# A change to a kernel

A Trainium2 kernel in raw Bass. Each change is traced through the code before it is run; then its result is given, and at the end why.

## The inputs

From the reference program:

~~~python
kernel_name = 'mk_conv_attn_hybrid_d4_conv_nhwc96_r4_de6c17'
~~~

The reference program's inputs, by name, type and shape:

~~~text
x: float32 [32, 56, 56, 24]
L0_conv_ln1_g: float32 [24]
L0_conv_ln1_b: float32 [24]
L0_conv_wq: float32 [24, 24]
L0_conv_wk: float32 [24, 24]
L0_conv_wv: float32 [24, 24]
L0_conv_wo: float32 [24, 24]
L0_conv_bo: float32 [24]
L0_conv_w1: float32 [24, 96]
L0_conv_b1: float32 [96]
L0_conv_w2: float32 [96, 24]
L0_conv_b2: float32 [24]
L0_conv_ln2_g: float32 [24]
L0_conv_ln2_b: float32 [24]
L1_conv_ln_w: float32 [24]
L1_conv_ln_b: float32 [24]
L1_conv_w_in: float32 [24, 96]
L1_conv_b_in: float32 [96]
L1_conv_conv_w: float32 [3, 3, 48, 24]
L1_conv_conv_b: float32 [24]
L2_attn_w1: float32 [48, 24]
L2_attn_bn1_gamma: float32 [48]
L2_attn_bn1_beta: float32 [48]
L2_attn_bn1_mean: float32 [48]
L2_attn_bn1_var: float32 [48]
L2_attn_r: float32 [48, 48]
L2_attn_i: float32 [48, 48]
L2_attn_rb: float32 [48]
L2_attn_ib: float32 [48]
L2_attn_w2: float32 [24, 48]
L2_attn_bn2_gamma: float32 [24]
L2_attn_bn2_beta: float32 [24]
L2_attn_bn2_mean: float32 [24]
L2_attn_bn2_var: float32 [24]
L2_ffn_W1: float32 [96, 24]
L2_ffn_b1: float32 [96]
L2_ffn_W2: float32 [24, 96]
L2_ffn_b2: float32 [24]
L3_attn_w1: float32 [48, 24]
L3_attn_bn1_gamma: float32 [48]
L3_attn_bn1_beta: float32 [48]
L3_attn_bn1_mean: float32 [48]
L3_attn_bn1_var: float32 [48]
L3_attn_r: float32 [48, 48]
L3_attn_i: float32 [48, 48]
L3_attn_rb: float32 [48]
L3_attn_ib: float32 [48]
L3_attn_w2: float32 [24, 48]
L3_attn_bn2_gamma: float32 [24]
L3_attn_bn2_beta: float32 [24]
L3_attn_bn2_mean: float32 [24]
L3_attn_bn2_var: float32 [24]
L3_ffn_W1: float32 [96, 24]
L3_ffn_b1: float32 [96]
L3_ffn_W2: float32 [24, 96]
L3_ffn_b2: float32 [24]
~~~

## The kernel

This version passes the check below. Parts that the changes do not touch are left out, as marked.

~~~python
import numpy as np
from contextlib import ExitStack
import concourse.bass as bass
from concourse import mybir
from concourse.alu_op_type import AluOpType as ALU
F32 = mybir.dt.float32
F16 = mybir.dt.float16
F8 = mybir.dt.float8e5
ACT = mybir.ActivationFunctionType
AX = mybir.AxisListType
B, HW, C = 32, 56, 24
NTOK = HW * HW
QI = 4
NQ = B // QI
RW = 32
WS, SHIFT, NH, DH = 7, 3, 3, 8
L = WS * WS
NW = HW // WS
TW = NW * L
HID = 96
HC = HID // RW
CI = 48
TR = 8
TT = TR * HW
NT = HW // TR
EPS = 1e-5
BIG = 1e30
LOOK = 2
PAIR = 2 * CI
UP = 12
VW = DH + 1
HEADS_OF = [(0, 1), (2, 0), (1, 2)]
PADW = HW + 2
KEEP = [("center", 128), ("variance", 128), ("istack", L), ("ident", 2 * L), ("qmask", 2),
        ("hmask", 3), ("half", 2), ("vmask", 2 * VW), ("wo", 128), ("w2", HC * 128),
        ("bo", 1), ("b2", 1), ("cb", 1), ("f1", 2 * HW), ("f3", 2 * HW),
        ("R0", PAIR), ("R1", PAIR), ("E0", 8 * PAIR), ("E1", 8 * PAIR)]
NBN = 2 * (QI * CI + 2 * RW + 1)
RAW = [("d1", 128), ("d2", 128), ("wq", 128), ("wk", 128), ("wv", 3 * QI * 2 * VW), ("w1", HC * 128),
       ("win", CI), ("d3", RW), ("conv", 9 * RW), ("m28", QI * CI), ("block", QI),
# ... lines 41 to 44 left out
def offsets(table):
    at, out = 0, {}
    for name, n in table:
        out[name] = (at, n)
        at += n
    return out, at
KEEP_AT, KEEP_N = offsets(KEEP)
RAW_AT, RAW_N = offsets(RAW)
LN_WIN1, LN_WIN2, LN_CONV = 0, 1, 2
def LN_MIX(l):
    return 3 + 2 * l
def LN_FFN(l):
    return 4 + 2 * l
CONV_SLOTS = NT + 1
FFN_SLOTS = NT + 3
def _tile_order():
    order = [(w, i) for w in (LN_WIN1, LN_WIN2) for i in range(NW)] + [(LN_CONV, 0), (LN_CONV, 1)]
    for s in range(CONV_SLOTS):
        order += [(w, i) for w, i in ((LN_CONV, s + 2), (LN_MIX(0), s - 1)) if 0 <= i < NT]
    for l in range(2):
        for s in range(FFN_SLOTS):
            if s < NT:
                order.append((LN_FFN(l), s))
            if l == 0 and 0 <= s - 2 < NT:
                order.append((LN_MIX(1), s - 2))
    return order
LN_ORDER = _tile_order()
LN_N = len(LN_ORDER)
LN_AT = {t: k for k, t in enumerate(LN_ORDER)}
N_DOUBLED = NW + 2 * NT
def center_bank(k):
    which, i = LN_ORDER[k]
    if which <= LN_WIN2:
        return 4 + i % 4
    if which == LN_CONV:
        return i % 2
    return {LN_MIX(0): 4, LN_MIX(1): 1}.get(which, 0)
def variance_bank(k):
    which, i = LN_ORDER[k]
    if which <= LN_CONV:
        return 2 + i % 2
    return {LN_MIX(0): 5, LN_MIX(1): 3}.get(which, 2)
def user_before(bank, k):
    same = [j for j in range(k) if bank(j) == bank(k)]
    return same[-1] if same else None
MLP_ORDER = [NW - 1] + list(range(NW - 1))
def rows_needed(i):
    return min((TR * i + TR - 1 - SHIFT) // WS, NW - 2) + 2
ST_H, ST_F1, ST_F2, ST_I1, ST_I2 = range(5)
ST_STEPS = [HW // 4, PAIR // 8, HW // 4, PAIR // 8, HW // 8]
PAIR_STEPS = sum(ST_STEPS)
LAYER_STEPS = 2 * PAIR_STEPS + NT
def step_of(l, g, stage, j=0):
    if stage is None:
        return l * LAYER_STEPS + 2 * PAIR_STEPS + j
    return l * LAYER_STEPS + g * PAIR_STEPS + sum(ST_STEPS[:stage]) + j
def on_scalar(n):
    n %= LAYER_STEPS
    if n >= 2 * PAIR_STEPS:
        return False
    n %= PAIR_STEPS
    return n >= ST_STEPS[0] and n % 2 == 0
def scalar_fills(n):
    return sum(on_scalar(i) for i in range(n))
def vector_fills(n):
    return n - scalar_fills(n)
FILLS = 2 * LAYER_STEPS
SC_FILLS, VE_FILLS = scalar_fills(FILLS), vector_fills(FILLS)
def build_kernel(nc, x, keep, raw, g2, g4, out, nq=NQ):
    ctx = ExitStack()
    with ctx:
        def sb(name, shape, dt=F32):
            return ctx.enter_context(nc.sbuf_tensor(name, shape, dt))
        def sem(name):
            return ctx.enter_context(nc.semaphore(name))
# ... lines 120 to 123 left out
        xs = sb("xs", [128, NTOK])
        xh = sb("xh", [128, 2 * NTOK])
        act_bias = sb("act_bias", [128, 2])
        sq = sb("sq", [128, 2, TT])
# ... lines 128 to 142 left out
        area_h = sb("area_h", [128, 64 * PAIR])
        area_t = sb("area_t", [128, HW * PAIR])
        area_z = sb("area_z", [112, PAIR, 64])
        area_y = sb("area_y", [128, NTOK])
        ps = ctx.enter_context(nc.psum_tensor("ps", [128, 8, 512], F32))
        def K(name):
            at, n = KEEP_AT[name]
            return keep_sb[:, at:at + n]
        def R(name):
            at, n = RAW_AT[name]
            return xh[:, at:at + n]
        xhf = xh[:, 0:NTOK]
        xh2w = xh[:, :].rearrange("p (w d n) -> p w d n", d=2, n=L)
        xh2c = xh[:, :].rearrange("p (w d h) -> p w d h", d=2, h=HW)
        def part(area, at, *shape):
            n = int(np.prod(shape))
            v = area[:, at:at + n]
            if len(shape) == 2:
                v = v.rearrange("p (a b) -> p a b", b=shape[1])
            if len(shape) == 3:
                v = v.rearrange("p (a b c) -> p a b c", b=shape[1], c=shape[2])
            return v, at + n
        at = 0
        qbd, at = part(area_h, at, 2, NW, 2 * L)
        km, at = part(area_h, at, 2, NW, NH * L)
        vbd, at = part(area_h, at, 2, UP, QI * 2 * VW)
        at = 0
        sx, at = part(area_t, at, 2, 6 * L)
        pr, at = part(area_t, at, 2, 6 * L)
        pt, at = part(area_t, at, 3, 6 * L)
        ot, at = part(area_t, at, 2, TW)
        mx, at = part(area_t, at, 2, 6)
        rec, at = part(area_t, at, 3 * NW)
        rm, at = part(area_t, at, 2, 3 * NW)
        hid, _ = part(area_y, 0, 2, HC, TW)
        pad = area_t[:, 0:PADW * PADW].rearrange("p (h w) -> p h w", w=PADW)
        en, at = part(area_t, PADW * PADW, TT)
        ln1, at = part(area_t, at, TT)
        sg, at = part(area_t, at, TT)
        yc, at = part(area_t, at, TT)
        assert at <= HW * PAIR
        h1 = area_h[:, :].rearrange("p (w s) -> p w s", s=PAIR)
        vv = area_h[:, 0:PAIR * HW].rearrange("p (s n) -> p s n", n=HW)
        tt = area_t[:, :].rearrange("p (k s) -> p k s", s=PAIR)
        yy = [area_y[:, :], area_t[:, 0:NTOK]]
        xq8 = area_h[:, 0:NTOK // 4].bitcast(F8)
        at = NTOK // 4
# ... lines 190 to 198 left out
        assert at + TT // 2 <= HW * PAIR
        loaded = sem("weights_loaded")
        x_loaded = sem("x_loaded")
        stored = sem("quad_stored")
        su_pe, su_ve, su_sc = sem("setup_product"), sem("setup_vector"), sem("setup_root")
        centered, squared, var_made, logged, root, normed = (
            sem("centered"), sem("squared"), sem("variance_made"), sem("variance_logged"),
            sem("inverse_deviation"), sem("tile_normed"))
        q_made, k_made, v_made = sem("q_made"), sem("k_made"), sem("v_made")
        q_kept, k_kept, v_kept = sem("q_kept"), sem("k_kept"), sem("v_kept")
        scored, maxed, shifted, exped = (sem("scores_made"), sem("row_max"), sem("scores_shifted"),
                                         sem("probs_ready"))
        turned, turn_kept, weighed = sem("probs_turned"), sem("turned_probs_kept"), sem("values_weighed")
        inv_sum, inv_split, out_normed = sem("sum_inverted"), sem("inverse_split"), sem("out_normed")
        out_half, out_kept, projected, attended = (
            sem("pair_out_turned"), sem("turned_out_kept"), sem("projected"), sem("attention_added"))
        up_made, geglu, down_made, mlp_added, reordered = (
            sem("mlp_up"), sem("gelu_done"), sem("mlp_down"), sem("mlp_added"), sem("tile_reordered"))
        border, conved, neg_exped, log1ped, sigmoided, silued, conv_added = (
            sem("border_zeroed"), sem("conv_made"), sem("conv_negative_exp"), sem("conv_log"),
            sem("conv_sigmoid"), sem("silu_done"), sem("conv_added"))
        doubled = sem("tile_doubled")
        extra, filled, sc_kept, ve_kept = (
            sem("bias_columns_copied"), sem("mixer_filled"), sem("mixer_kept_by_scalar"),
            sem("mixer_kept_by_vector"))
        f_up, f_half, f_relu, f_hid, f_down, f_out, f_bias, ffn_added = (
            sem("ffn_up"), sem("ffn_up_half"), sem("ffn_relu"), sem("ffn_hidden"), sem("ffn_down"),
            sem("ffn_down_half"), sem("ffn_biased"), sem("ffn_added"))
        passed_pe, passed_ve, passed_gp = sem("pe_passed"), sem("vector_passed"), sem("gpsimd_passed")
        N_WIN, N_SETUP_VE = 27, 31
        block = ctx.enter_context(nc.Block())
        @block.sync
        def _(sp):
            sp.dma_start(keep_sb[:, :], keep).then_inc(loaded, 16)
            sp.dma_start(xh[:, 0:RAW_N], raw).then_inc(loaded, 16)
            sp.dma_start(g2_sb[:, :, :], g2).then_inc(loaded, 16)
            sp.dma_start(g4_sb[:, :, :], g4).then_inc(loaded, 16)
            sp.sem_inc(stored, 1)
            def load(q):
                sp.dma_start(xw[:, :], x[bass.ds(q, 1), :, :].rearrange("a p n -> (a p) n")
                             ).then_inc(x_loaded, 16)
            def store(q):
                sp.wait_ge(ffn_added, q * 2 * NT + 2 * NT)
                for j in range(QI):
                    sp.dma_start(out[bass.ds(q, 1), C * j:C * j + C, :].rearrange("a p n -> (a p) n"),
                                 xs[RW * j:RW * j + C, :]).then_inc(stored, 16)
# ... lines 245 to 312 left out
        def _(act):
            act.wait_ge(su_ve, 1)
            act.activation(R("var"), R("var"), ACT.Sqrt).then_inc(su_sc, 1)
            def square(q, which, i):
                k = LN_AT[which, i]
                w = TW if which <= LN_WIN2 else TT
                act.wait_ge(centered, q * LN_N + k + 1)
                if k >= 2:
                    act.wait_ge(var_made, q * LN_N + k - 1)
                act.activation(sq[:, k % 2, 0:w], ps[:, center_bank(k), 0:w], ACT.Square
                               ).then_inc(squared, 1)
            def invert(q, which, i):
                k = LN_AT[which, i]
                w = TW if which <= LN_WIN2 else TT
                act.wait_ge(var_made, q * LN_N + k + 1)
                act.activation(lv[:, k % 2, 0:w], ps[:, variance_bank(k), 0:w], ACT.Ln
                               ).then_inc(logged, 1)
                if k >= 2:
                    act.wait_ge(normed, q * LN_N + k - 1)
                act.wait_ge(logged, q * LN_N + k + 1)
                act.activation(rs[:, k % 2, 0:w], lv[:, k % 2, 0:w], ACT.Exp, scale=-0.5
                               ).then_inc(root, 1)
            def norm(q, which):
                for i in range(NW + 1):
                    if i < NW:
                        square(q, which, i)
                    if i >= 1:
                        invert(q, which, i - 1)
            def keep_q(q, t):
                act.wait_ge(q_made, q * NW + t + 1)
                if t >= 2:
                    act.wait_ge(scored, q * 64 + 8 * t - 8)
                for b in range(2):
                    ins = act.activation(qbd[:, t % 2, :, L * b:L * b + L],
                                         ps[:, 0, 0:TW].rearrange("p (w n) -> p w n", n=L), ACT.Copy, scale=K("qmask")[:, b:b + 1])
                ins.then_inc(q_kept, 1)
            def window_attention(q):
                keep_q(q, 0)
                for s in range(-LOOK, 64 + 5):
                    if s % 8 == 4 and s // 8 + 1 < NW:
                        keep_q(q, s // 8 + 1)
                    k = s + 1
                    if 0 <= k < 64:
                        act.wait_ge(shifted, q * 64 + k + 1)
                        if k >= 2:
                            act.wait_ge(turned, q * 64 + k - 1)
                        act.activation(pr[0:98, k % 2, :], sx[0:98, k % 2, :], ACT.Exp
                                       ).then_inc(exped, 1)
                    k = s
                    if 0 <= k < 64:
                        act.wait_ge(turned, q * 64 + k + 1)
                        if k >= 3:
                            act.wait_ge(weighed, q * 64 + k - 2)
                        act.activation(pt[0:98, k % 3, :], ps[0:98, 5 + k % 2, 0:6 * L], ACT.Copy
                                       ).then_inc(turn_kept, 1)
                    if s >= 10 and (s - 3) % 8 == 7:
                        t = (s - 3) // 8
                        act.wait_ge(out_half, q * 16 + 2 * t + 2)
                        act.activation(ot[:, t % 2, :], ps[:, 1, 0:TW], ACT.Copy
                                       ).then_inc(out_kept, 1)
            def mlp(q):
                for i in range(NW):
                    for m in range(HC):
                        act.wait_ge(up_made, q * HC * NW + HC * i + m + 1)
                        if m == 0 and i >= 2:
                            act.wait_ge(down_made, q * NW + i - 1)
                        act.activation(hid[:, i % 2, m, :], ps[:, 3 * (i % 2) + m, 0:TW], ACT.Gelu
                                       ).then_inc(geglu, 1)
            def conv(q):
# ... lines 382 to 386 left out
                for s in range(CONV_SLOTS):
# ... lines 388 to 393 left out
                    if s < NT:
                        k = q * NT + s
                        act.wait_ge(conved, k + 1)
                        act.activation(en, ps[:, 6 + s % 2, 0:TT], ACT.Exp, scale=-1.0,
                                       bias=act_bias[:, 0:1]).then_inc(neg_exped, 1)
                        act.wait_ge(neg_exped, k + 1)
# ... lines 400 to 402 left out
                        act.wait_ge(log1ped, k + 1)
                        act.activation(sg, ln1, ACT.Exp, scale=-1.0).then_inc(sigmoided, 1)
                    if s >= 1:
                        invert(q, LN_MIX(0), s - 1)
            def mixer(q, l):
                for g in range(2):
                    for st in range(1, 5):
                        for j in range(ST_STEPS[st]):
                            n = step_of(l, g, st, j)
                            if on_scalar(n):
                                act.wait_ge(filled, q * FILLS + n + 1)
                                dst, src = mixer_move(g, st, j, n)
                                act.activation(dst, src, ACT.Relu if st == ST_F2 else ACT.Copy
                                               ).then_inc(sc_kept, 1)
            def ffn(q, l):
# ... lines 418 to 452 left out
        def _(ve):
            n_su = [0]
            def su(ins):
                n_su[0] += 1
                ins.then_inc(su_ve, 1)
                ve.wait_ge(su_ve, n_su[0])
# ... lines 459 to 462 left out
            su(ve.tensor_tensor(R("gamma"), R("gamma"), R("var"), ALU.mult))
            su(ve.tensor_tensor(R("mean"), R("mean"), R("gamma"), ALU.mult))
            su(ve.tensor_tensor(R("beta"), R("beta"), R("mean"), ALU.subtract))
            for l in range(2):
                a, b = l * QI * CI, (l + 1) * QI * CI
                su(ve.tensor_tensor(R("mean")[:, a:b], R("m28"), R("beta")[:, a:b], ALU.mult))
                su(ve.tensor_tensor(R("var")[:, a:b], R(f"mix1_{l}"), R("gamma")[:, a:b], ALU.mult))
                su(ve.tensor_tensor(mix1[:, l, :], R("var")[:, a:b], R("mean")[:, a:b], ALU.add))
                a = 2 * QI * CI + l * 2 * RW
                su(ve.tensor_tensor(mix2[:, l, :], R(f"mix2_{l}")[0:PAIR, :],
                                    R("gamma")[0:PAIR, a:a + 2 * RW], ALU.mult))
                su(ve.tensor_copy(ffn1[:, l, :, :].rearrange("p m n -> p (m n)"), R(f"ffn1_{l}"),
                                  saturate=False))
                su(ve.tensor_copy(ffn2[:, l, :, :].rearrange("p m n -> p (m n)"), R(f"ffn2_{l}"),
                                  saturate=False))
            su(ve.tensor_copy(bn_bias[:, :], R("beta")[:, NBN - 2:NBN]))
            su(ve.tensor_scalar(act_bias[:, 0:1], K("cb"), -1.0, None, ALU.mult))
            su(ve.tensor_scalar(act_bias[:, 1:2], K("cb"), 0.0, 1.0, ALU.mult, ALU.add))
            su(ve.tensor_copy(fb8[:, :], R("fb"), saturate=False))
            su(ve.tensor_copy(fb[:, :], fb8[:, :]))
            ve.wait_ge(su_pe, 5)
            su(ve.tensor_scalar(wq[:, :], ps[:, 0, 0:128], float(DH) ** -0.5, None, ALU.mult))
            su(ve.tensor_copy(wk[:, :], ps[:, 1, 0:128]))
            su(ve.tensor_copy(wv[:, :, :], ps[:, 2, 0:3 * QI * 2 * VW].rearrange("p (t n) -> p t n", t=3)))
            su(ve.tensor_copy(w1[:, :, :], ps[:, 3, 0:HC * 128].rearrange("p (t n) -> p t n", t=HC)))
            su(ve.tensor_copy(R("d1")[0:CI, :].rearrange("p (j n) -> p j n", n=RW),
                              ps[0:CI, 4, 0:RW].unsqueeze(1).broadcast_to([CI, QI, RW])))
            n_win = n_su[0]
            assert n_win == N_WIN, n_win
            ve.wait_ge(su_pe, 6)
            for j in range(QI):
                su(ve.tensor_scalar(wconv[:, :, j, :],
                                    ps[:, 5, 0:9 * RW].rearrange("p (t n) -> p t n", t=9),
                                    R("block")[:, j:j + 1], None, ALU.mult))
            assert n_su[0] == N_SETUP_VE, n_su[0]
            def scale(q, which, i, o, **kw):
                k = LN_AT[which, i]
                w = TW if which <= LN_WIN2 else TT
                ve.wait_ge(root, q * LN_N + k + 1)
                a, b = ps[:, center_bank(k), 0:w], rs[:, k % 2, 0:w]
                if len(o.shape) == 3:
                    a, b = (v.rearrange("p (h w) -> p h w", w=o.shape[2]) for v in (a, b))
                if kw:
                    ve.sem_inc(passed_ve, 1)
                ve.tensor_tensor(o, a, b, ALU.mult, **kw).then_inc(normed, 1)
            def scale_conv(q, i):
                scale(q, LN_CONV, i, pad[:, 1 + TR * i:1 + TR * i + TR, 1:1 + HW])
            def scale_mix(q, l, i):
                scale(q, LN_MIX(l), i,
                      xh2c[:, :, 0, TR * i:TR * i + TR].rearrange("p w h -> p h w"))
            def keep_kv(q, t):
                ve.wait_ge(k_made, q * NW + t + 1)
                if t >= 2:
                    ve.wait_ge(scored, q * 64 + 8 * t - 8)
                for h in range(NH):
                    ins = ve.tensor_scalar(
                        km[:, t % 2, :, h * L:h * L + L],
                        ps[:, 1, 0:TW].rearrange("p (w n) -> p w n", n=L),
                        K("hmask")[:, h:h + 1], None, ALU.mult)
                ins.then_inc(k_kept, 1)
                for c in range(2):
                    ve.wait_ge(v_made, q * 2 * NW + 2 * t + c + 1)
                    if c == 0 and t >= 2:
                        ve.wait_ge(weighed, q * 64 + 8 * t - 8)
                    dst = vbd[0:98, t % 2, 6 * c:6 * c + 6, :].rearrange("p u (j n) -> p (u j) n", n=2 * VW)
                    src = ps[0:98, 2 if c == 0 else 0, 0:6 * QI * 2 * VW].rearrange(
                        "p (u n) -> p u n", n=2 * VW)
                    ve.tensor_tensor(dst, src, K("vmask")[0:98, :].unsqueeze(1).broadcast_to(
                        [98, 6 * QI, 2 * VW]), ALU.mult).then_inc(v_kept, 1)
            def window_attention(q):
                keep_kv(q, 0)
                for s in range(-LOOK, 64 + 5):
                    k = s + 1
                    if 0 <= k < 64:
                        src = ps[0:98, 3 + k % 2, 0:6 * L].rearrange("p (u n) -> p u n", n=L)
                        ve.wait_ge(scored, q * 64 + k + 1)
                        ve.tensor_reduce(mx[0:98, k % 2, :], src, AX.X, ALU.max).then_inc(maxed, 1)
                        if k >= 2:
                            ve.wait_ge(exped, q * 64 + k - 1)
                        ve.wait_ge(maxed, q * 64 + k + 1)
                        ve.tensor_tensor(
                            sx[0:98, k % 2, :].rearrange("p (u n) -> p u n", n=L), src,
                            mx[0:98, k % 2, :].unsqueeze(2).broadcast_to([98, 6, L]),
                            ALU.subtract).then_inc(shifted, 1)
                    if s % 8 == 4 and s // 8 + 1 < NW:
                        keep_kv(q, s // 8 + 1)
                    if s >= 5 and (s - 2) % 4 == 3 and s - 2 < 64:
                        gq = (s - 2) // 4
                        t, g = gq // 2, gq % 2
                        ve.wait_ge(weighed, q * 64 + 4 * gq + 4)
                        po = ps[0:98, 7, 0:2 * 24 * VW].rearrange("p (j u n) -> p j u n", j=2, n=VW)
                        ve.reciprocal(rec[0:98, :], po[:, 0, :, DH]).then_inc(inv_sum, 1)
                        ve.wait_ge(inv_sum, q * 16 + gq + 1)
                        for j in range(2):
                            ins = ve.tensor_scalar(rm[0:98, j, :], rec[0:98, :],
                                                   K("half")[0:98, j:j + 1], None, ALU.mult)
                        ins.then_inc(inv_split, 1)
                        ve.wait_ge(inv_split, q * 16 + gq + 1)
                        if gq >= 2:
                            ve.wait_ge(out_half, q * 16 + gq - 1)
                        for j in range(2):
                            ins = ve.tensor_tensor(
                                onb[:, gq % 2, :, j, 0:C].rearrange("p w (h d) -> p w h d", h=NH),
                                po[:, j, :, 0:DH].rearrange("p (w h) d -> p w h d", h=NH),
                                rm[0:98, j, :].rearrange("p (w h) -> p w h", h=NH).unsqueeze(3)
                                .broadcast_to([98, NW, NH, DH]), ALU.mult)
                        ins.then_inc(out_normed, 1)
                    if s >= 11 and (s - 4) % 8 == 7:
                        t = (s - 4) // 8
                        ve.wait_ge(projected, q * NW + t + 1)
                        sl = slice(TW * t, TW * t + TW)
                        ve.scalar_tensor_tensor(xw[:, sl], ps[:, 2, 0:TW], K("bo"), xw[:, sl],
                                                ALU.add, ALU.add).then_inc(attended, 1)
            def mlp(q):
                for i in range(NW):
                    ve.wait_ge(down_made, q * NW + i + 1)
                    row = MLP_ORDER[i]
                    sl = slice(TW * row, TW * row + TW)
                    ve.scalar_tensor_tensor(xw[:, sl], ps[:, 6 + i % 2, 0:TW], K("b2"), xw[:, sl],
                                            ALU.add, ALU.add).then_inc(mlp_added, 1)
            def conv(q):
                scale_conv(q, 0)
                scale_conv(q, 1)
                for s in range(CONV_SLOTS):
                    if s + 2 < NT:
                        scale_conv(q, s + 2)
                    if s < NT:
# ... lines 590 to 592 left out
                        ve.scalar_tensor_tensor(yc, ps[:, 6 + s % 2, 0:TT], K("cb"), sg,
                                                ALU.add, ALU.mult).then_inc(silued, 1)
                        ve.wait_ge(silued, k + 1)
                        ve.tensor_tensor(xs[:, sl], xs[:, sl], yc, ALU.add).then_inc(conv_added, 1)
                    if s >= 1:
                        scale_mix(q, 0, s - 1)
            def mixer(q, l):
                for g in range(2):
                    for j in range(ST_STEPS[ST_H]):
                        n = step_of(l, g, ST_H, j)
                        ve.wait_ge(filled, q * FILLS + n + 1)
                        ve.scalar_tensor_tensor(
                            h1[0:112, 4 * j:4 * j + 4, :],
                            ps[0:112, 4 + n % 4, 0:4 * PAIR].rearrange("p (w s) -> p w s", s=PAIR), 0.0,
                            K(f"R{l}")[0:112, :].unsqueeze(1).broadcast_to([112, 4, PAIR]),
                            ALU.max, ALU.mult).then_inc(ve_kept, 1)
                    for st in range(1, 5):
                        for j in range(ST_STEPS[st]):
                            n = step_of(l, g, st, j)
                            if not on_scalar(n):
                                ve.wait_ge(filled, q * FILLS + n + 1)
                                dst, src = mixer_move(g, st, j, n)
                                if st == ST_F2:
                                    ins = ve.tensor_scalar(dst, src, 0.0, None, ALU.max)
                                else:
                                    ins = ve.tensor_copy(dst, src)
                                ins.then_inc(ve_kept, 1)
            def ffn(q, l):
                o = l * (HC + 1)
                for s in range(FFN_SLOTS):
# ... lines 623 to 642 left out
                    if 0 <= s - 1 < NT:
                        b, k = (s - 1) % 2, l * NT + s - 1
                        for m in range(HC):
# ... lines 646 to 648 left out
                            ve.tensor_scalar(r16[:, m, :], a16[:, b, m, :], fb[:, o + m:o + m + 1],
                                             0.0, ALU.add, ALU.max).then_inc(f_relu, 1)
                        ve.wait_ge(f_relu, (q * 2 * NT + k + 1) * HC)
                        if k >= 2:
# ... lines 653 to 655 left out
            with ve.Fori(0, nq) as q:
                for i in range(NW):
                    scale(q, LN_WIN1, i, xh2w[:, NW * i:NW * i + NW, 0, :])
                window_attention(q)
                for i in range(NW):
                    scale(q, LN_WIN2, i, xhf[:, TW * i:TW * i + TW])
                mlp(q)
                conv(q)
# ... lines 664 to 667 left out
        def _(pe):
            def mm(o, a, b, start=True, stop=True):
                return pe.matmul(o, a, b, start=start, stop=stop)
            pe.wait_ge(loaded, 64)
            mm(ps[:, 0, 0:128], R("d1"), R("wq")).then_inc(su_pe, 1)
            mm(ps[:, 1, 0:128], R("d1"), R("wk")).then_inc(su_pe, 1)
            mm(ps[:, 2, 0:3 * QI * 2 * VW], R("d1"), R("wv")).then_inc(su_pe, 1)
            mm(ps[:, 3, 0:HC * 128], R("d2"), R("w1")).then_inc(su_pe, 1)
            mm(ps[0:CI, 4, 0:RW], R("win")[0:RW, :], R("d3")[0:RW, :]).then_inc(su_pe, 1)
            pe.wait_ge(su_ve, N_WIN)
            mm(ps[:, 5, 0:9 * RW], R("d1")[0:CI, :], R("conv")[0:CI, :]).then_inc(su_pe, 1)
            pe.wait_ge(su_ve, N_SETUP_VE)
            pe.wait_ge(extra, 2)
            def center(q, which, i, src):
                k = LN_AT[which, i]
                w = TW if which <= LN_WIN2 else TT
                before = user_before(center_bank, k)
                if before is not None:
                    pe.wait_ge(normed, q * LN_N + before + 1)
                mm(ps[:, center_bank(k), 0:w], K("center"), src[:, w * i:w * i + w]
                   ).then_inc(centered, 1)
            def variance(q, which, i):
                k = LN_AT[which, i]
                w = TW if which <= LN_WIN2 else TT
                before = user_before(variance_bank, k)
                pe.wait_ge(squared, q * LN_N + k + 1)
                if before is not None:
                    pe.wait_ge(logged, q * LN_N + before + 1)
                mm(ps[:, variance_bank(k), 0:w], K("variance"), sq[:, k % 2, 0:w]
                   ).then_inc(var_made, 1)
            def norm(q, which):
                for i in range(-2, NW):
                    if i + 2 < NW:
                        center(q, which, i + 2, xw)
                    if i >= 0:
                        variance(q, which, i)
            def project_qkv(q, t):
                xt = xh2w[:, NW * t:NW * t + NW, 0, :]
                x2 = xh[:, 2 * TW * t:2 * TW * t + 2 * TW]
                if t >= 1:
                    pe.wait_ge(v_kept, q * 2 * NW + 2 * t)
                mm(ps[:, 0, 0:TW].rearrange("p (w n) -> p w n", n=L), wq[:, :], xt).then_inc(q_made, 1)
                if t >= 2:
                    pe.wait_ge(out_kept, q * NW + t - 1)
                mm(ps[:, 1, 0:TW].rearrange("p (w n) -> p w n", n=L), wk[:, :], xt).then_inc(k_made, 1)
                if t >= 2:
                    pe.wait_ge(attended, q * NW + t - 1)
                for c in range(2):
                    bank = 2 if c == 0 else 0
                    if c == 1:
                        pe.wait_ge(q_kept, q * NW + t + 1)
                    for i in range(6):
                        up = 6 * c + i
                        wa, wb = 2 * up // NH, (2 * up + 1) // NH
                        o = L * (wa + wb)
                        toks = x2[:, o:o + 2 * L]
                        ins = mm(ps[0:98, bank, 72 * i:72 * i + 72], toks, wv[:, up % 3, :])
                    ins.then_inc(v_made, 1)
            def window_attention(q):
                pe.wait_ge(doubled, q * N_DOUBLED + NW)
                project_qkv(q, 0)
                for s in range(-LOOK, 64 + 5):
                    if s % 8 == 4 and s // 8 + 1 < NW:
                        project_qkv(q, s // 8 + 1)
                    k = s + LOOK
                    if k < 64:
                        t, g, cw = k // 8, k // 4 % 2, k % 4
                        if k % 8 == 0:
                            pe.wait_ge(q_kept, q * NW + t + 1)
                            pe.wait_ge(k_kept, q * NW + t + 1)
                        if k >= 2:
                            pe.wait_ge(shifted, q * 64 + k - 1)
                        r = slice(64 * g, 64 * g + 64)
                        for w in (2 * cw, 2 * cw + 1):
                            ins = mm(ps[0:98, 3 + k % 2, 147 * (w % 2):147 * (w % 2) + 147],
                                     qbd[r, t % 2, w, :], km[r, t % 2, w, :])
                        ins.then_inc(scored, 1)
                    k = s
                    if 0 <= k < 64:
                        pe.wait_ge(exped, q * 64 + k + 1)
                        if k >= 2:
                            pe.wait_ge(turn_kept, q * 64 + k - 1)
                        for i in range(3):
                            ins = pe.transpose(ps[0:98, 5 + k % 2, 98 * i:98 * i + 98],
                                               pr[0:98, k % 2, 98 * i:98 * i + 98],
                                               K("ident")[0:98, :])
                        ins.then_inc(turned, 1)
                    k = s - 2
                    if 0 <= k < 64:
                        t, g, cw = k // 8, k // 4 % 2, k % 4
                        pe.wait_ge(turn_kept, q * 64 + k + 1)
                        if k % 8 == 0:
                            pe.wait_ge(v_kept, q * 2 * NW + 2 * t + 2)
                        if k % 4 == 0 and k >= 4:
                            pe.wait_ge(out_normed, q * 16 + k // 4)
                        po = ps[0:98, 7, 0:2 * 24 * VW].rearrange("p (j n) -> p j n", j=2)
                        for i in range(3):
                            up = 3 * cw + i
                            va = vbd[0:98, t % 2, up, 36 * g:36 * g + 36].rearrange(
                                "p (j n) -> p j n", j=2)
                            ins = mm(po[:, :, 18 * up:18 * up + 18],
                                     pt[0:98, k % 3, 98 * i:98 * i + 98], va)
                        ins.then_inc(weighed, 1)
                    if s >= 6 and (s - 3) % 4 == 3 and s - 3 < 64:
                        gq = (s - 3) // 4
                        t, g = gq // 2, gq % 2
                        pe.wait_ge(out_normed, q * 16 + gq + 1)
                        if g == 0:
                            if t + 1 < NW:
                                pe.wait_ge(k_kept, q * NW + t + 2)
                            elif t >= 1:
                                pe.wait_ge(out_kept, q * NW + t)
                        for w in range(NW):
                            ins = mm(ps[64 * g:64 * g + 64, 1, L * w:L * w + L],
                                     onb[0:98, gq % 2, w, :, :], K("istack")[0:98, :])
                        ins.then_inc(out_half, 1)
                    if s >= 11 and (s - 4) % 8 == 7:
                        t = (s - 4) // 8
                        pe.wait_ge(out_kept, q * NW + t + 1)
                        if t + 1 < NW:
                            pe.wait_ge(v_kept, q * 2 * NW + 2 * t + 3)
                        elif t >= 1:
                            pe.wait_ge(attended, q * NW + t)
                        mm(ps[:, 2, 0:TW], K("wo"), ot[:, t % 2, :]).then_inc(projected, 1)
            def mlp(q):
                pe.wait_ge(normed, q * LN_N + LN_AT[LN_WIN2, NW - 1] + 1)
                w2 = K("w2").rearrange("p (m n) -> p m n", m=HC)
                for i in range(NW + 1):
                    if i < NW:
                        for m in range(HC):
# ... lines 798 to 800 left out
                            mm(ps[:, 3 * (i % 2) + m, 0:TW], w1[:, m, :],
                               xhf[:, TW * row:TW * row + TW]).then_inc(up_made, 1)
                    if i >= 1:
                        i1 = i - 1
# ... lines 805 to 812 left out
                def center_conv(i):
                    pe.wait_ge(reordered, q * NW + rows_needed(i))
                    center(q, LN_CONV, i, xs)
                def taps(i, first, end):
                    for tap in range(first, end):
                        dy, dx = tap // 3, tap % 3
                        ins = mm(ps[:, 6 + i % 2, 0:TT].rearrange("p (h w) -> p h w", w=HW),
                                 wconv[:, tap, :, :].rearrange("p j n -> p (j n)"),
                                 pad[:, TR * i + dy:TR * i + dy + TR, dx:dx + HW],
                                 start=tap == 0, stop=tap == 8)
                    return ins
# ... lines 824 to 847 left out
                def bank_free(n):
                    if n % LAYER_STEPS >= 4:
                        if on_scalar(n - 4):
                            pe.wait_ge(sc_kept, q * SC_FILLS + scalar_fills(n - 3))
                        else:
                            pe.wait_ge(ve_kept, q * VE_FILLS + vector_fills(n - 3))
                def all_kept(n):
                    if scalar_fills(n):
                        pe.wait_ge(sc_kept, q * SC_FILLS + scalar_fills(n))
                    pe.wait_ge(ve_kept, q * VE_FILLS + vector_fills(n))
# ... lines 858 to 909 left out
            def ffn(q, l):
                for s in range(FFN_SLOTS):
                    if s < NT:
                        if s >= 3:
                            pe.wait_ge(f_out, q * 2 * NT + l * NT + s - 2)
                        elif s >= 1:
                            pe.wait_ge(ve_kept, q * VE_FILLS + vector_fills(step_of(l, 0, None, s)))
                        for g in range(2):
                            ins = mm(ps[64 * g:64 * g + 64, 7, 0:TT], mix2[:, l, :],
# ... lines 919 to 924 left out
                    if 0 <= s - 2 < NT:
                        i = s - 2
                        k = q * 2 * NT + l * NT + i
                        if s < NT:
                            pe.wait_ge(ve_kept, q * VE_FILLS + vector_fills(step_of(l, 0, None, s) + 1))
                        else:
                            pe.wait_ge(f_out, k)
# ... lines 932 to 947 left out
                    if s < NT:
                        pe.wait_ge(ve_kept, q * VE_FILLS + vector_fills(step_of(l, 0, None, s) + 1))
                        center(q, LN_FFN(l), s, xs)
                    if l == 0 and 0 <= s - 2 < NT:
# ... lines 952 to 965 left out
def _pack(table, parts):
    at, n = offsets(table)
    a = np.zeros((128, n), np.float32)
    for name, (o, w) in at.items():
        p = parts[name]
        a[:p.shape[0], o:o + w] = p.reshape(p.shape[0], w)
    return a
def _blocks(a, rows, cols, cw):
    o = np.zeros((QI, RW, a.shape[1], QI, cw), np.float32)
    for j in range(QI):
        o[j, :rows, :, j, :cols] = a[:rows, :, :cols]
    return o.reshape(QI * RW, a.shape[1], QI * cw)
def _column(v, n=QI):
    o = np.zeros((n, RW), np.float32)
    o[:, :C] = v
    return o.reshape(-1, 1)
def _gain(g, b):
    o = np.zeros((RW, RW), np.float32)
    o[range(RW), range(RW)] = 1
    o[range(C), range(C)] = g
    o[:C, 28] = b
    return o
def _constants():
# ... lines 989 to 997 left out
    c["istack"] = np.tile(np.eye(L), (2, 1))
# ... lines 999 to 1002 left out
    half = (p[:2 * L, None] // L == np.arange(2)).astype(float)
# ... lines 1004 to 1024 left out
def kernel(**inputs):
# ... lines 1026 to 1068 left out
    for n, fill in (("gamma", 0), ("beta", 0), ("mean", 0), ("var", 1)):
        v = np.full((128, NBN), fill, np.float32)
        for l in range(2):
            bn = "L%d_attn_bn%%d_%s" % (l + 2, n)
            v[:, l * QI * CI:(l + 1) * QI * CI] = np.tile(a[bn % 1], QI)
# ... lines 1074 to 1079 left out
    for l in range(2):
# ... lines 1081 to 1089 left out
        p[f"R{l}"] = np.tile(np.repeat(np.stack([rd, idg]), HW, axis=0), (1, 2))
# ... lines 1091 to 1095 left out
        fb[:, l, :HC] = np.tile(a[t + "b1"].reshape(HC, RW).T, (QI, 1))
# ... lines 1097 to 1100 left out
    args = [nc.dram_tensor(n, v.shape, F32, kind="ExternalInput").ap() for n, v in arrays.items()]
    args.append(nc.dram_tensor("y_out", (NQ, QI * C, NTOK), F32, kind="ExternalOutput").ap())
# ... lines 1103 to 1107 left out
~~~

## The check

Each version is built for the chip and then run in the instruction-level simulator with its race detector on. The run must end, and the outputs must be finite and agree with the reference within bounds. A version can fail by a data race, a semaphore race, a deadlock, NaN or inf, wrong values, a read of memory that it has not written, or a refusal by the build. The simulator fills memory that was never written with NaN and refuses most reads of bytes that still belong to an earlier tile.

## Change 1, to the kernel above

~~~diff
--- before.py
+++ after.py
@@ -25,7 +25,7 @@
 NT = HW // TR
 EPS = 1e-5
 BIG = 1e30
-LOOK = 2
+LOOK = 3
 PAIR = 2 * CI
 UP = 12
 VW = DH + 1
@@ -173,7 +173,6 @@
         ot, at = part(area_t, at, 2, TW)
         mx, at = part(area_t, at, 2, 6)
         rec, at = part(area_t, at, 3 * NW)
-        rm, at = part(area_t, at, 2, 3 * NW)
         hid, _ = part(area_y, 0, 2, HC, TW)
         pad = area_t[:, 0:PADW * PADW].rearrange("p (h w) -> p h w", w=PADW)
         en, at = part(area_t, PADW * PADW, TT)
@@ -209,7 +208,7 @@
         scored, maxed, shifted, exped = (sem("scores_made"), sem("row_max"), sem("scores_shifted"),
                                          sem("probs_ready"))
         turned, turn_kept, weighed = sem("probs_turned"), sem("turned_probs_kept"), sem("values_weighed")
-        inv_sum, inv_split, out_normed = sem("sum_inverted"), sem("inverse_split"), sem("out_normed")
+        inv_sum, out_normed = sem("sum_inverted"), sem("out_normed")
         out_half, out_kept, projected, attended = (
             sem("pair_out_turned"), sem("turned_out_kept"), sem("projected"), sem("attention_added"))
         up_made, geglu, down_made, mlp_added, reordered = (
@@ -338,7 +337,7 @@
                         square(q, which, i)
                     if i >= 1:
                         invert(q, which, i - 1)
-            def keep_q(q, t):
+            def keep_qk(q, t):
                 act.wait_ge(q_made, q * NW + t + 1)
                 if t >= 2:
                     act.wait_ge(scored, q * 64 + 8 * t - 8)
@@ -346,11 +345,17 @@
                     ins = act.activation(qbd[:, t % 2, :, L * b:L * b + L],
                                          ps[:, 0, 0:TW].rearrange("p (w n) -> p w n", n=L), ACT.Copy, scale=K("qmask")[:, b:b + 1])
                 ins.then_inc(q_kept, 1)
+                act.wait_ge(k_made, q * NW + t + 1)
+                for h in range(NH):
+                    ins = act.activation(km[:, t % 2, :, h * L:h * L + L],
+                                         ps[:, 1, 0:TW].rearrange("p (w n) -> p w n", n=L),
+                                         ACT.Copy, scale=K("hmask")[:, h:h + 1])
+                ins.then_inc(k_kept, 1)
             def window_attention(q):
-                keep_q(q, 0)
+                keep_qk(q, 0)
                 for s in range(-LOOK, 64 + 5):
-                    if s % 8 == 4 and s // 8 + 1 < NW:
-                        keep_q(q, s // 8 + 1)
+                    if s % 8 == 3 and 0 < s // 8 + 1 < NW:
+                        keep_qk(q, s // 8 + 1)
                     k = s + 1
                     if 0 <= k < 64:
                         act.wait_ge(shifted, q * 64 + k + 1)
@@ -363,7 +368,7 @@
                         act.wait_ge(turned, q * 64 + k + 1)
                         if k >= 3:
                             act.wait_ge(weighed, q * 64 + k - 2)
-                        act.activation(pt[0:98, k % 3, :], ps[0:98, 5 + k % 2, 0:6 * L], ACT.Copy
+                        act.activation(pt[0:98, k % 3, :], ps[0:98, 6, 0:6 * L], ACT.Copy
                                        ).then_inc(turn_kept, 1)
                     if s >= 10 and (s - 3) % 8 == 7:
                         t = (s - 3) // 8
@@ -510,16 +515,7 @@
             def scale_mix(q, l, i):
                 scale(q, LN_MIX(l), i,
                       xh2c[:, :, 0, TR * i:TR * i + TR].rearrange("p w h -> p h w"))
-            def keep_kv(q, t):
-                ve.wait_ge(k_made, q * NW + t + 1)
-                if t >= 2:
-                    ve.wait_ge(scored, q * 64 + 8 * t - 8)
-                for h in range(NH):
-                    ins = ve.tensor_scalar(
-                        km[:, t % 2, :, h * L:h * L + L],
-                        ps[:, 1, 0:TW].rearrange("p (w n) -> p w n", n=L),
-                        K("hmask")[:, h:h + 1], None, ALU.mult)
-                ins.then_inc(k_kept, 1)
+            def keep_v(q, t):
                 for c in range(2):
                     ve.wait_ge(v_made, q * 2 * NW + 2 * t + c + 1)
                     if c == 0 and t >= 2:
@@ -530,22 +526,27 @@
                     ve.tensor_tensor(dst, src, K("vmask")[0:98, :].unsqueeze(1).broadcast_to(
                         [98, 6 * QI, 2 * VW]), ALU.mult).then_inc(v_kept, 1)
             def window_attention(q):
-                keep_kv(q, 0)
+                keep_v(q, 0)
                 for s in range(-LOOK, 64 + 5):
+                    k = s + 2
+                    if 0 <= k < 64:
+                        ve.wait_ge(scored, q * 64 + k + 1)
+                        ve.tensor_reduce(
+                            mx[0:98, k % 2, :],
+                            ps[0:98, 3 + k % 3, 0:6 * L].rearrange("p (u n) -> p u n", n=L),
+                            AX.X, ALU.max).then_inc(maxed, 1)
                     k = s + 1
                     if 0 <= k < 64:
-                        src = ps[0:98, 3 + k % 2, 0:6 * L].rearrange("p (u n) -> p u n", n=L)
-                        ve.wait_ge(scored, q * 64 + k + 1)
-                        ve.tensor_reduce(mx[0:98, k % 2, :], src, AX.X, ALU.max).then_inc(maxed, 1)
                         if k >= 2:
                             ve.wait_ge(exped, q * 64 + k - 1)
                         ve.wait_ge(maxed, q * 64 + k + 1)
                         ve.tensor_tensor(
-                            sx[0:98, k % 2, :].rearrange("p (u n) -> p u n", n=L), src,
+                            sx[0:98, k % 2, :].rearrange("p (u n) -> p u n", n=L),
+                            ps[0:98, 3 + k % 3, 0:6 * L].rearrange("p (u n) -> p u n", n=L),
                             mx[0:98, k % 2, :].unsqueeze(2).broadcast_to([98, 6, L]),
                             ALU.subtract).then_inc(shifted, 1)
-                    if s % 8 == 4 and s // 8 + 1 < NW:
-                        keep_kv(q, s // 8 + 1)
+                    if s % 8 == 4 and 0 < s // 8 + 1 < NW:
+                        keep_v(q, s // 8 + 1)
                     if s >= 5 and (s - 2) % 4 == 3 and s - 2 < 64:
                         gq = (s - 2) // 4
                         t, g = gq // 2, gq % 2
@@ -553,19 +554,15 @@
                         po = ps[0:98, 7, 0:2 * 24 * VW].rearrange("p (j u n) -> p j u n", j=2, n=VW)
                         ve.reciprocal(rec[0:98, :], po[:, 0, :, DH]).then_inc(inv_sum, 1)
                         ve.wait_ge(inv_sum, q * 16 + gq + 1)
-                        for j in range(2):
-                            ins = ve.tensor_scalar(rm[0:98, j, :], rec[0:98, :],
-                                                   K("half")[0:98, j:j + 1], None, ALU.mult)
-                        ins.then_inc(inv_split, 1)
-                        ve.wait_ge(inv_split, q * 16 + gq + 1)
                         if gq >= 2:
                             ve.wait_ge(out_half, q * 16 + gq - 1)
                         for j in range(2):
-                            ins = ve.tensor_tensor(
+                            ins = ve.scalar_tensor_tensor(
                                 onb[:, gq % 2, :, j, 0:C].rearrange("p w (h d) -> p w h d", h=NH),
                                 po[:, j, :, 0:DH].rearrange("p (w h) d -> p w h d", h=NH),
-                                rm[0:98, j, :].rearrange("p (w h) -> p w h", h=NH).unsqueeze(3)
-                                .broadcast_to([98, NW, NH, DH]), ALU.mult)
+                                K("half")[0:98, j:j + 1],
+                                rec[0:98, :].rearrange("p (w h) -> p w h", h=NH).unsqueeze(3)
+                                .broadcast_to([98, NW, NH, DH]), ALU.mult, ALU.mult)
                         ins.then_inc(out_normed, 1)
                     if s >= 11 and (s - 4) % 8 == 7:
                         t = (s - 4) // 8
@@ -701,15 +698,16 @@
                         center(q, which, i + 2, xw)
                     if i >= 0:
                         variance(q, which, i)
-            def project_qkv(q, t):
+            def project_qk(q, t):
                 xt = xh2w[:, NW * t:NW * t + NW, 0, :]
-                x2 = xh[:, 2 * TW * t:2 * TW * t + 2 * TW]
                 if t >= 1:
                     pe.wait_ge(v_kept, q * 2 * NW + 2 * t)
                 mm(ps[:, 0, 0:TW].rearrange("p (w n) -> p w n", n=L), wq[:, :], xt).then_inc(q_made, 1)
                 if t >= 2:
                     pe.wait_ge(out_kept, q * NW + t - 1)
                 mm(ps[:, 1, 0:TW].rearrange("p (w n) -> p w n", n=L), wk[:, :], xt).then_inc(k_made, 1)
+            def project_v(q, t):
+                x2 = xh[:, 2 * TW * t:2 * TW * t + 2 * TW]
                 if t >= 2:
                     pe.wait_ge(attended, q * NW + t - 1)
                 for c in range(2):
@@ -725,30 +723,33 @@
                     ins.then_inc(v_made, 1)
             def window_attention(q):
                 pe.wait_ge(doubled, q * N_DOUBLED + NW)
-                project_qkv(q, 0)
+                project_qk(q, 0)
+                project_v(q, 0)
                 for s in range(-LOOK, 64 + 5):
-                    if s % 8 == 4 and s // 8 + 1 < NW:
-                        project_qkv(q, s // 8 + 1)
+                    if s % 8 == 3 and 0 < s // 8 + 1 < NW:
+                        project_qk(q, s // 8 + 1)
+                    if s % 8 == 4 and 0 < s // 8 + 1 < NW:
+                        project_v(q, s // 8 + 1)
                     k = s + LOOK
                     if k < 64:
                         t, g, cw = k // 8, k // 4 % 2, k % 4
                         if k % 8 == 0:
                             pe.wait_ge(q_kept, q * NW + t + 1)
                             pe.wait_ge(k_kept, q * NW + t + 1)
-                        if k >= 2:
-                            pe.wait_ge(shifted, q * 64 + k - 1)
+                        if k >= 3:
+                            pe.wait_ge(shifted, q * 64 + k - 2)
                         r = slice(64 * g, 64 * g + 64)
                         for w in (2 * cw, 2 * cw + 1):
-                            ins = mm(ps[0:98, 3 + k % 2, 147 * (w % 2):147 * (w % 2) + 147],
+                            ins = mm(ps[0:98, 3 + k % 3, 147 * (w % 2):147 * (w % 2) + 147],
                                      qbd[r, t % 2, w, :], km[r, t % 2, w, :])
                         ins.then_inc(scored, 1)
                     k = s
                     if 0 <= k < 64:
                         pe.wait_ge(exped, q * 64 + k + 1)
-                        if k >= 2:
-                            pe.wait_ge(turn_kept, q * 64 + k - 1)
+                        if k >= 1:
+                            pe.wait_ge(turn_kept, q * 64 + k)
                         for i in range(3):
-                            ins = pe.transpose(ps[0:98, 5 + k % 2, 98 * i:98 * i + 98],
+                            ins = pe.transpose(ps[0:98, 6, 98 * i:98 * i + 98],
                                                pr[0:98, k % 2, 98 * i:98 * i + 98],
                                                K("ident")[0:98, :])
                         ins.then_inc(turned, 1)
~~~

### Trace

1. The diff in order:
   - `LOOK` goes 2 → 3.
   - `rm` and `inv_split` go.
   - `keep_q` becomes `keep_qk` on ScalarE: it also reads bank 1, writes `km` and increments `k_kept`. It moves to `s % 8 == 3`.
   - `pt` copies from bank 6 only.
   - `keep_kv` becomes `keep_v` on VectorE, without the `km` part.
   - The max of k = s+2 is split from the subtraction of k = s+1. Scores sit in bank `3 + k % 3`.
   - `onb` is made by two `scalar_tensor_tensor` from bank 7, `half` and `rec`.
   - PE splits `project_qkv` into `project_qk` (s%8==3) and `project_v` (s%8==4), and loosens the score wait to `shifted >= k-2`. Transposes use bank 6 and wait `turn_kept >= k`.

2. Loop ends. `s` starts at -3, where `s // 8 + 1` is 0 and `0 <` excludes it; residues there are 5, 6, 7, so no projection fires. PE makes scores 0, 1, 2 at s = -3, -2, -1. VectorE reduces k=0 at s=-2 and subtracts it at s=-1. The last score is k=63 at s=60, the last reduce at s=61, the last subtract at s=62. All counts reach 64 per trip.

3. Can a score overwrite a bank still being read? Score k reuses the bank of k-3. `shifted >= k-2` means subtraction k-3 is complete, and reduce k-3 preceded it through the `maxed` wait. For k=3 (bank 3): `shifted >= 1`, subtraction 0 done. For k=30 (bank 3): `shifted >= 28`, subtraction 27 done.

4. Bank 5 was a transpose bank; now bank 6 is the only one. `turn_kept >= k` puts copy k-1 before transpose k, and `turned >= k+1` puts transpose k before copy k. `pt` slot k%3 is guarded by `weighed >= k-2`, `pr` by `turned >= k-1`. No two engines share bank 6 unordered.

5. Bank 1, with tile numbers. k of tile 1 is written at s=3; tile 0's k was read before `k_kept >= 1`, which PE waited for at score 0. The turned output of tile 0 enters bank 1 at s=6 after `k_kept >= 2`, which now comes from ScalarE. ScalarE copies it at s=10 (`out_half >= 2`), and k of tile 2 at s=11 waits `out_kept >= 1`. At the end, t=7 takes the `elif` with `out_kept >= 7`, and tile 7's k was already kept before score 56.

6. Banks 0 and 2. q(t) waits `v_kept >= 2t`; the second half of v waits `q_kept >= t+1` before bank 0. `project_v(2)` at s=12 waits `attended >= 1`, which follows the read of bank 2 at s=11. For t=1 the earlier `v_kept >= 2` in `project_qk` covers bank 2. The projection at s=11 waits `v_kept >= 3`, so bank 2's v of tile 1 has been taken.

7. Moved `km` writes: is the slot free? `keep_qk(2)` waits `scored >= 8`, so tile 0's scores have finished reading slot 0 of both `qbd` and `km`; ScalarE then continues in queue order. PE reads `km` of tile t after `k_kept >= t+1`. All 128 partitions of bank 1 are written by the `wk` product, and `hmask` has three columns, so nothing unwritten is read. The Copy-with-column-scale form is the one `qmask` already uses. A new trip's `km` writes follow `k_made`, behind PE's `doubled` wait.

8. Can the engines wait on each other for ever? At step s, PE's score s+3 needs subtraction s, from VectorE step s-1; that needs scores through s+1, from PE step s-2, and `exped >= s-1`, from an earlier ScalarE step. PE's transpose s needs exp s and copy s-1, both in ScalarE step s-1; that copy needs transpose s-1 and `weighed >= s-3`, already met by PE step s-2. At s=11, PE needs `out_kept >= 1` from ScalarE step 10, which needs PE's `out_half` at s=10, which needs VectorE's normalisation at s=9, which needs `weighed >= 8` from PE s=9. At s=12, `attended >= 1` comes from VectorE s=11, whose `projected >= 1` is issued by PE at s=11. Every dependence points to an earlier place, so no cycle closes.

9. `mx` has two slots. Reduce k writes slot k%2 at step k-2, directly after subtraction k-2, which reads the same slot. Is that overwrite held? Its wait `scored >= k+1` only implies `shifted >= k-2`, hence subtraction k-3, so for most k no semaphore covers it. Both are VectorE instructions on one in-order queue. The Trainium skill's VectorE page places the next operation after the previous one's last input is consumed; its warning concerns reading a result written just before (RAW), whereas this is write after read. The reduce's output also needs its whole input row first. The RAW direction, reduce k to subtraction k, is closed by `ve.wait_ge(maxed, q * 64 + k + 1)`; reduce k+1 lies ahead of that wait, but increments arrive in queue order, so k+1 cannot be met without reduce k. Physically sound; a detector stricter about same-engine order is the remaining doubt.

10. `scalar_tensor_tensor` for `onb`: one PSUM tensor input, one SBUF tensor, one SBUF column, so the skill's limit of one PSUM tensor input holds. The result is po·half·rec, equal to po·(rec·half) up to rounding. Shapes are [98, 8, 3, 8] on each side. Patterns collapse: po to 24×8, `rec` to 24 with 8 repeats, and the output's h and d are contiguous, giving 8×24. The Trainium skill does not state this instruction's dimension limit; the mixer already uses it with two free dims. RAW on `rec` is closed by `inv_sum`. Rewriting `rec` at gq+1 follows `weighed >= 4gq+8`, and PE's k%4==0 product waited `out_normed >= gq+1`, so its reads are over.

11. Removed names. `rm` and `inv_split` have no printed user left; the `en` offset is absolute, so `at` after `rec` is unused. Parts of `conv`, `ffn`, `mixer`, `kernel` and other blocks are left out and are not judged. WIN2 centring reuses banks 4–7; the line ordering it after `attended` falls in a left-out part. The last `attended` follows all VectorE score reads, and bank 6's last copy is ordered by the weighing wait.

12. Weighing: bank rotation, slots, counts and progress all close. The riskiest new access is the `mx` overwrite by the reduce right behind the subtraction, closed by VectorE's queue order with inputs consumed first. Second is the three-dim form of `scalar_tensor_tensor`, whose operands collapse to two. The forecast is a pass, with a reported data race on `mx` as the main alternative.

Verdict before the run: it passes the check (chance of passing: 75 in 100).

### Result

The version failed with a data race.

~~~text
RaceCondition: Single-core race (core 0)
WRITE(area_t) without proper synchronization with prior op READ(area_t) which is DVE instruction #44, but this WRITE is only synchronized with DVE instructions through #42.
Prior Instruction I-2406 : DVE TensorTensor wait:S[row_max]>=R[DVE_tmp_2397] out=[dt.float32@area_t_set:[[5376, 98], [1, 294]]] in=[dt.float32@ps_set+1536:[[4096, 98], [1, 294]], dt.float32@area_t_set+2842:[[5376, 98], [1, 6], [0, 49]]] op=AluOpType.subtract  update:S[scores_shifted]++1
Current Instruction I-2410 : DVE TensorReduce wait:S[scores_made]>=R[DVE_tmp_2407] out=[dt.float32@area_t_set+2842:[[5376, 98], [1, 6]]] in=[dt.float32@ps_set+2560:[[4096, 98], [49, 6], [1, 49]]] op=AluOpType.max axis=AxisListType.X  update:S[row_max]++1
~~~

## Trying a fix

Step 9 of the trace found the uncovered overwrite. The message's reduction I-2410 reads bank 5 (`ps_set+2560`), so k=2; subtraction I-2406, #44, reads bank 3, so k=0. Both use `mx` slot 0 at 2842, and queue order alone did not satisfy the check.

~~~diff
--- before.py
+++ after.py
@@ -532,4 +532,6 @@
                     if 0 <= k < 64:
                         ve.wait_ge(scored, q * 64 + k + 1)
+                        if k >= 2:
+                            ve.wait_ge(shifted, q * 64 + k - 1)
                         ve.tensor_reduce(
                             mx[0:98, k % 2, :],
~~~

Reduction k overwrites the slot of subtraction k-2. The count `q * 64 + k - 1` includes that subtraction, which VectorE issued one step earlier, so the wait cannot deadlock; later `shifted` increments follow the wait in the queue. The `rec`, `sx`, `km` and bank waits recount correctly. The remaining risk is a hidden second fault, above all in the new `scalar_tensor_tensor` patterns or in left-out bank handovers, and a pass is likely. Chance of passing: 86 in 100.

The patched version passed the check.

The run confirms that a wait for subtraction k-2 before reduction k closes the reported race and that this check finds no second fault behind it; the patched version was not run on a chip. It cures the fault with the order that two `mx` slots need. A third `mx` slot was another place. The banks and the slot alone would also fit k=8 and k=6; the number #44 settles on k=2 and k=0. After 31 setup instructions, eight scalings and two `keep_v` products, reductions 0 and 1 are #42 and #43 and subtraction 0 is #44.

## Why change 1 failed

The rule, from the message: for this check, DVE queue order does not put a write after an earlier read; a wait or an explicit drain must. In the passing kernel, score k waited for `shifted` k-1 on PE, which covered the last reader of the reused `mx` slot. Whether a chip would show harm is unsettled: the Trainium skill's VectorE page reports stale data for same-engine read-after-write, which is another order of accesses.

The trace in hindsight. Step 9 found the exact place, and even wrote that "no semaphore covers it", then closed it on queue order: "Both are VectorE instructions on one in-order queue." It took issue order as enough, although it left a stricter detector as its remaining doubt. Its support was also thin. The VectorE page says that a next operation "that is not held starts earlier"; here all operands start at partition 0, so by that page's model the reduction is likely not held.

The arithmetic was printed: two slots need subtraction k-2, and the loosened score wait gives k-3. For k=2, PE's score has no `shifted` wait at all, because of `if k >= 3:`. Step 3 counted the three score banks correctly, but the same distance was not enough for the two slots of `mx`. Step 12's "slots, counts and progress all close" therefore fails for `mx` under this check. The deciding counts in steps 2, 3 and 8 hold.

To carry over. When a lookahead grows and a cross-engine wait is loosened by one, recount every buffer which that wait protected indirectly, here the two-slot `mx` as well as the score banks. This check does not accept DVE queue order in place of a semaphore for a write after a read.
